# A change to a kernel

A Trainium2 kernel in raw Bass for eight cores. Each change is traced through the code before it is run; then its result is given, and at the end why.

## The inputs

From the reference program:

~~~python
kernel_name = 'mk_sandwich_d1_jaxref_1024_971cbe'
def setup_inputs(seed: int = 0):
    np.random.seed(seed)
    _w = jnp.asarray
    def _L0_attn_setup():
        import jax, jax.numpy as jnp
        import numpy as np
        B, N, D_IN, D_OUT = (4, 2048, 1024, 1024)
        key = jax.random.key(seed)
        k = jax.random.split(key, 6)
        x = jax.random.normal(k[0], (B, N, D_IN), dtype=jnp.float32)
        sc_in = 1.0 / np.sqrt(D_IN)
        sc_out = 1.0 / np.sqrt(D_OUT)
        W_spin = jax.random.uniform(k[1], (D_OUT, D_IN), jnp.float32, -sc_in, sc_in)
        b_spin = jax.random.uniform(k[2], (D_OUT,), jnp.float32, -sc_in, sc_in)
        W_global = jax.random.uniform(k[3], (D_OUT, D_OUT), jnp.float32, -sc_out, sc_out)
        W_J = jax.random.uniform(k[4], (D_OUT, D_OUT), jnp.float32, -sc_out, sc_out)
        beta = jnp.ones((1,), dtype=jnp.float32)
        return {'x': x, 'W_spin': W_spin, 'b_spin': b_spin, 'W_global': W_global, 'W_J': W_J, 'beta': beta}
    _L0_attn_in = _L0_attn_setup()
    def _L0_ffn_setup():
        import jax, jax.numpy as jnp
        import numpy as np
        DIM = 1024
        HIDDEN = 3072
        SCALE = 1.0 / 127.0
        def _dequant(w_int, dtype):
            return w_int.astype(dtype) * jnp.asarray(SCALE, dtype)
        key = jax.random.key(seed)
        k_x, k_g, k_u, k_d = jax.random.split(key, 4)
        x = jax.random.normal(k_x, (4, 2048, DIM), dtype=jnp.float32)
        w_gate = jax.random.randint(k_g, (HIDDEN, DIM), -127, 128, dtype=jnp.int32)
        w_up = jax.random.randint(k_u, (HIDDEN, DIM), -127, 128, dtype=jnp.int32)
        w_down = jax.random.randint(k_d, (DIM, HIDDEN), -127, 128, dtype=jnp.int32)
        return {'x': x, 'w_gate': w_gate, 'w_up': w_up, 'w_down': w_down}
    _L0_ffn_in = _L0_ffn_setup()
    _d = {
        "L0_attn_x": _L0_attn_in["x"],
        "L0_attn_W_spin": _L0_attn_in["W_spin"],
        "L0_attn_b_spin": _L0_attn_in["b_spin"],
        "L0_attn_W_global": _L0_attn_in["W_global"],
        "L0_attn_W_J": _L0_attn_in["W_J"],
        "L0_attn_beta": _L0_attn_in["beta"],
        "L0_ffn_w_gate": _L0_ffn_in["w_gate"],
        "L0_ffn_w_up": _L0_ffn_in["w_up"],
        "L0_ffn_w_down": _L0_ffn_in["w_down"],
    }
    _x0 = _d["L0_attn_x"]
    _d["L0_attn_x"] = jax.random.normal(jax.random.fold_in(jax.random.key(seed), 1), (4, 4096, 1024), dtype=_x0.dtype)
    del _x0
    return _d
~~~

## The kernel

This version passes the check below. Parts that the changes do not touch are left out, as marked.

~~~python
import numpy as np
from contextlib import ExitStack
import concourse.bass as bass
import concourse.mybir as mybir
from concourse.bass_utils import run_bass_kernel_spmd
F32 = mybir.dt.float32
BF16 = mybir.dt.bfloat16
I32 = mybir.dt.int32
AF = mybir.ActivationFunctionType
ALU = mybir.AluOpType
AX = mybir.AxisListType
P = 128
N = 4096
T = 2048
D = 1024
H = 3072
KC = D // P
HC = H // P
NT = N // P
NQ = T // P
NBLK = N // 512
EPS = 1e-5
INV32 = 1.0 / 32.0
INV127 = 1.0 / 127.0
RSQRT_MAGIC = float(0x5F3759DF)
KB = 1024
XSLOTS = 8
XAHEAD = 6
PHASE_A = ([("s", 0, 0), ("s", 1, 0), ("s", 0, 1), ("s", 1, 1)]
# ... lines 30 to 32 left out
DONE = {(kind, b): 4 * pos + 4 for pos, (kind, b, h) in enumerate(PHASE_A)
        if h == 1}
N_GRP = 4 * len(PHASE_A)
NPT = 8
SCALED_BY = "dadaadad"
UNITS = ([(0, 0), (0, 1), (0, 2), (1, 0), (1, 1), (1, 2), (0, 3), (1, 3)]
         + [(hb, tb) for hb in range(2, HC) for tb in range(4)])
N_UNIT = len(UNITS)
LAST_UNIT = {hb: max(n for n, u in enumerate(UNITS) if u[0] == hb)
             for hb in range(HC)}
def build_program():
    nc = bass.Bass("TRN2", target_bir_lowering=False)
    x_d = nc.dram_tensor("x", [N, D], F32, kind="ExternalInput").ap()
    wspT_d = nc.dram_tensor("wspT", [D, D], F32, kind="ExternalInput").ap()
    wjT_d = nc.dram_tensor("wjT", [D, D], F32, kind="ExternalInput").ap()
    wglT_d = nc.dram_tensor("wglT", [D, D], F32, kind="ExternalInput").ap()
    bcol_d = nc.dram_tensor("b_col", [P, KC], F32, kind="ExternalInput").ap()
    beta_d = nc.dram_tensor("beta_col", [P, 1], F32, kind="ExternalInput").ap()
    wg_d = nc.dram_tensor("wg", [HC, P, KC, P], I32, kind="ExternalInput").ap()
    wu_d = nc.dram_tensor("wu", [HC, P, KC, P], I32, kind="ExternalInput").ap()
    wdT_d = nc.dram_tensor("wdT", [H, D], I32, kind="ExternalInput").ap()
    out_d = nc.dram_tensor("out", [T, D], F32, kind="ExternalOutput").ap()
    x1_d = nc.dram_tensor("x1_sc", [T, D], F32, kind="ExternalOutput").ap()
    x_t = x_d.rearrange("(k p) d -> k p d", p=P)
    x1_t = x1_d.rearrange("(k p) d -> k p d", p=P)
    out_t = out_d.rearrange("(k p) d -> k p d", p=P)
# ... lines 59 to 61 left out
    wd_r = wdT_d.rearrange("(c p) d -> p c d", p=P)
    ctx = ExitStack()
    with ctx:
        def sem(name):
            return ctx.enter_context(nc.semaphore(name))
        def sems(name, n):
            return [sem(f"{name}{i}") for i in range(n)]
# ... lines 69 to 77 left out
        d_xn2T = sem("d_xn2T")
        d_xr = sems("d_xr", 2)
        d_x1st = sems("d_x1st", 2)
        d_gu = sems("d_gu", 3)
        d_wd = sem("d_wd")
        d_x1ld = sems("d_x1ld", 4)
        d_out = sems("d_out", 4)
        v_seq = sem("v_seq")
# ... lines 86 to 94 left out
        v_x1 = sem("v_x1")
        v_xn2 = sem("v_xn2")
        v_h = sem("v_h")
        v_var4 = sem("v_var4")
        v_c4 = sem("v_c4")
        v_o = sem("v_o")
        a_h2 = sem("a_h2")
# ... lines 102 to 106 left out
        a_exp = sem("a_exp")
        a_tanh = sem("a_tanh")
        a_silu = sem("a_silu")
        a_sd4 = sem("a_sd4")
        a_out = sem("a_out")
        p_tr = sem("p_tr")
        p_grp = sem("p_grp")
        p_g = sem("p_g")
        p_qk = sem("p_qk")
        p_pv = sem("p_pv")
        p_gate = sem("p_gate")
        p_up = sem("p_up")
        p_dn = sem("p_dn")
        l_sg = sem("l_sg")
        base = (nc.sbuf_base + 31) // 32 * 32
        def at(name, shape, dt, off):
            return nc.alloc_sbuf_tensor_at(name, shape, dt, offset=base + off)
        eT = at("eT", [P, KC, T], BF16, 0)
        xn2T = at("xn2T", [P, KC, T], BF16, 0)
        s_FM = at("s_FM", [P, KC, N], BF16, 32 * KB)
        s_tok = at("s_tok", [P, NT, D], BF16, 96 * KB)
        xs = at("xs", [P, XSLOTS, D], F32, 96 * KB)
# ... lines 129 to 141 left out
        mf_bc = at("mf_bc", [P, KC, P], BF16, 200 * KB)
        xn2 = at("xn2", [P, D], BF16, 202 * KB)
        ident = at("ident", [P, P], BF16, 202 * KB)
        wgu = at("wgu", [P, 3, 2, KC, P], BF16, 32 * KB)
        silu_b = at("silu_b", [P, 2, 512], F32, 44 * KB)
        h_act = at("h_act", [P, HC, T], BF16, 48 * KB)
        wdT = at("wdT_sb", [P, HC, D], BF16, 144 * KB)
        x1b = at("x1b", [P, 4, D], F32, 0)
        ob = at("ob", [P, 4, D], F32, 16 * KB)
        so = [204 * KB]
        def small(name, n):
            t = at(name, [P, n], F32, so[0])
            so[0] += (4 * n + 31) // 32 * 32
            return t
# ... lines 156 to 179 left out
        ps = ctx.enter_context(nc.psum_tensor("ps", [P, 8, 512], F32))
        def bank(i):
            return ps[:, i, :]
        def bank2(i):
            return ps[:, i:i + 2, :].rearrange("p a f -> p (a f)")
        def tbank(i):
            return ps[:, i, :].bitcast(BF16)
        def p_view(q):
            return S_sb[:, q, :].bitcast(BF16)[:, 0:1024]
        def scaled(k):
            e = SCALED_BY[k]
            return ({"d": v_xn, "a": a_xn}[e], SCALED_BY[:k + 1].count(e))
        ND0 = SCALED_BY.count("d")
        def pv_bank(t):
            return 6 if t < NQ - 1 else 2
        block = ctx.enter_context(nc.Block())
        def sync_prog(sp):
            def xn_transpose(k):
                b = k // 4
                sp.wait_ge(v_xn, ND0 + k - NPT + 1)
                if b >= 3:
                    sp.wait_ge(p_grp, DONE[("s", b - 3)])
                sp.dma_start_transpose(
                    out=xnT[b % 3][:, :, (k % 4) * P:(k % 4 + 1) * P],
                    in_=xn[:, k % XSLOTS, :]).then_inc(d_xnT[k % XSLOTS], 16)
# ... lines 205 to 235 left out
            for t in range(NQ + 2):
                u = t - 2
                for q in range(4):
# ... lines 239 to 247 left out
                    if q == 1 and u >= 0:
                        sp.wait_ge(v_xn2, u + 1)
                        sp.wait_ge(p_qk, 4 * (u + 1))
                        sp.dma_start_transpose(
                            out=xn2T[:, :, u * P:(u + 1) * P], in_=xn2[:]
                            ).then_inc(d_xn2T, 16)
            def x1_load(t):
                if t < 4:
                    sp.wait_ge(p_up, N_UNIT)
                    sp.wait_ge(d_x1st[t % 2], 16 * (NQ // 2))
                else:
                    sp.wait_ge(v_o, t - 3)
                sp.dma_start(out=x1b[:, t % 4, :], in_=x1_t[t]
                             ).then_inc(d_x1ld[t % 4], 16)
            for t in range(4):
                x1_load(t)
            for t in range(NQ):
                if t + 4 < NQ:
                    x1_load(t + 4)
                if t < NQ - 1:
                    sp.wait_ge(a_out, t + 1)
                    sp.dma_start(out=out_t[t], in_=ob[:, t % 4, :]
                                 ).then_inc(d_out[t % 4], 16)
            sp.wait_ge(v_o, NQ + 1)
            sp.dma_start(out=out_t[NQ - 1][:, 512:D], in_=ob[:, 3, 512:D]
                         ).then_inc(d_out[3], 16)
            for i in range(4):
                sp.wait_ge(d_out[i], 16 * (NQ // 4) + (16 if i == 3 else 0))
            for i in range(2):
                sp.wait_ge(d_x1st[i], 16 * (NQ // 2))
        def pool_prog(gp):
            gp.dma_start(out=b_col[:], in_=bcol_d).then_inc(d_small, 16)
# ... lines 280 to 301 left out
                             ).then_inc(d_wgl, 16)
            for t in range(2):
                gp.dma_start(out=xr[:, t, :], in_=x_t[t]).then_inc(d_xr[t], 16)
            gp.wait_ge(v_g, 1)
            for t in range(1, NQ + 2):
                if t - 1 < NQ:
                    gp.wait_ge(d_stok[(t - 1) // 8], 128)
                    if t >= 2:
                        gp.wait_ge(a_tanh, t - 1)
                    gp.tensor_tensor(out=sg[:], in0=s_tok[:, t - 1, :],
                                     in1=g_bc[:], op=ALU.add
                                     ).then_inc(l_sg, 1)
                if t == NQ:
                    gp.wait_ge(p_qk, 4 * NQ)
                    gp.wait_ge(d_pT[3], 16 * NQ)
                    for hb in range(3):
                        gp.dma_start(out=wgu[:, hb, 0], in_=wg_d[hb]
                                     ).then_inc(d_gu[hb], 16)
                        gp.dma_start(out=wgu[:, hb, 1], in_=wu_d[hb]
                                     ).then_inc(d_gu[hb], 16)
                u = t - 2
                if u >= 0:
                    gp.wait_ge(v_x1, u + 1)
                    gp.dma_start(out=x1_t[u], in_=xr[:, u % 2, :]
                                 ).then_inc(d_x1st[u % 2], 16)
                    if t < NQ:
                        gp.wait_ge(d_x1st[t % 2], 16 * (t // 2))
                        gp.wait_ge(v_xn2, u + 1)
                        gp.dma_start(out=xr[:, t % 2, :], in_=x_t[t]
                                     ).then_inc(d_xr[t % 2], 16)
            gp.wait_ge(a_tanh, NQ)
            for hb in range(3, HC):
                gp.wait_ge(p_up, LAST_UNIT[hb - 3] + 1)
                gp.dma_start(out=wgu[:, hb % 3, 0], in_=wg_d[hb]
                             ).then_inc(d_gu[hb % 3], 16)
                gp.dma_start(out=wgu[:, hb % 3, 1], in_=wu_d[hb]
                             ).then_inc(d_gu[hb % 3], 16)
                if 6 <= hb < 18 and hb % 2 == 0:
                    i = (hb - 6) // 2
                    gp.dma_start(out=wdT[:, 4 * i:4 * i + 4, :],
                                 in_=wd_r[:, 4 * i:4 * i + 4, :]
                                 ).then_inc(d_wd, 16)
        def pe_prog(pe):
            def tile_transposes(k):
                pe.wait_ge(*scaled(k))
                for j in range(KC):
                    tr = pe.transpose(tbank(k)[:, j * P:(j + 1) * P],
                                      xn[:, k, j * P:(j + 1) * P], ident[:])
                tr.then_inc(p_tr, 1)
# ... lines 351 to 353 left out
            for pos, (kind, b, h) in enumerate(PHASE_A):
                w = wspT if kind == "s" else wjT
                b0 = 4 * (pos % 2)
                def moving(i):
                    if kind == "s":
                        return xnT[b % 3][:, i, :]
                    return s_FM[:, i, b * 512:(b + 1) * 512]
# ... lines 361 to 387 left out
                for c in range(4):
# ... lines 389 to 391 left out
                    for i in range(KC):
                        mm = pe.matmul(bank(b0 + c), w[:, i, o:o + P],
                                       moving(i), start=(i == 0),
                                       stop=(i == KC - 1))
                    mm.then_inc(p_grp, 1)
            def scores(t):
                for q in range(4):
                    n = 4 * t + q
                    slot = n % 3
                    if n < 3:
                        pe.wait_ge(a_ev, N_GRP - 8 + 2 * slot + 2)
                    else:
                        pe.wait_ge(v_sev, n - 2)
                    for half in range(2):
                        m0 = q * 1024 + half * 512
                        for j in range(KC):
                            mm = pe.matmul(bank(2 * slot + half),
                                           eT[:, j, t * P:(t + 1) * P],
                                           s_FM[:, j, m0:m0 + 512],
                                           start=(j == 0), stop=(j == KC - 1))
                    mm.then_inc(p_qk, 1)
            def values(t):
                for q in range(4):
                    if t == 0:
                        pe.wait_ge(d_stok[q], 128)
                        if q == 0:
                            pe.wait_ge(v_g, 1)
                    elif q == 0 and t < NQ - 1:
                        pe.wait_ge(v_z, t)
                    elif q == 0:
                        pe.wait_ge(v_sev, 4 * NQ)
                    pe.wait_ge(d_pT[q], 16 * (t + 1))
                    for nb in range(2):
                        for m in range(8 * q, 8 * q + 8):
                            mm = pe.matmul(bank(pv_bank(t) + nb), pT[:, m, :],
                                           s_tok[:, m, nb * 512:(nb + 1) * 512],
                                           start=(m == 0), stop=(m == NT - 1))
                    mm.then_inc(p_pv, 1)
# ... lines 430 to 433 left out
            for nb in range(2):
                for j in range(KC):
                    mm = pe.matmul(bank(6 + nb), mf_bc[:, j, :],
                                   wglT[:, j, nb * 512:(nb + 1) * 512],
                                   start=(j == 0), stop=(j == KC - 1))
            mm.then_inc(p_g, 1)
            for t in range(1, NQ):
                scores(t)
                values(t - 1)
            values(NQ - 1)
            for n, (hb, tb) in enumerate(UNITS):
                pe.wait_ge(d_gu[hb % 3], 32 * (hb // 3 + 1))
                pe.wait_ge(d_xn2T, 16 * (4 * tb + 4))
                if n < 2:
                    pe.wait_ge(v_sev, 4 * NQ)
                elif n < 4:
                    pe.wait_ge(v_z, NQ)
                else:
                    pe.wait_ge(a_silu, n - 3)
                for j in range(KC):
                    mm = pe.matmul(bank(n % 4), wgu[:, hb % 3, 0, j, :],
                                   xn2T[:, j, tb * 512:(tb + 1) * 512],
                                   start=(j == 0), stop=(j == KC - 1))
                mm.then_inc(p_gate, 1)
                if n >= 4:
                    pe.wait_ge(v_h, n - 3)
                for j in range(KC):
                    mm = pe.matmul(bank(4 + n % 4), wgu[:, hb % 3, 1, j, :],
                                   xn2T[:, j, tb * 512:(tb + 1) * 512],
                                   start=(j == 0), stop=(j == KC - 1))
                mm.then_inc(p_up, 1)
            pe.wait_ge(d_wd, 16 * 6)
            for t in range(NQ):
                slot = t % 4
                if t % 4 == 0:
                    pe.wait_ge(v_h, N_UNIT - 4 + t // 4 + 1)
                if t == 0:
                    pe.wait_ge(a_silu, N_UNIT - 2)
                elif t == 1:
                    pe.wait_ge(a_silu, N_UNIT)
                elif t == 2:
                    pe.wait_ge(v_h, N_UNIT - 2)
                elif t == 3:
                    pe.wait_ge(v_h, N_UNIT)
                else:
                    pe.wait_ge(v_o, t - 3)
                for nb in range(2):
                    for c in range(HC):
                        mm = pe.matmul(bank(2 * slot + nb),
                                       h_act[:, c, t * P:(t + 1) * P],
                                       wdT[:, c, nb * 512:(nb + 1) * 512],
                                       start=(c == 0), stop=(c == HC - 1))
                    mm.then_inc(p_dn, 1)
        def act_prog(s):
            for k in range(XSLOTS):
# ... lines 489 to 493 left out
            def xnT_copy(k):
                s.wait_ge(p_tr, k + 1)
                s.copy(out=xnT[k // 4][:, :, (k % 4) * P:(k % 4 + 1) * P],
                       in_=tbank(k).rearrange("p (j f) -> p j f", f=P)
                       ).then_inc(a_xnT, 1)
            def sqrt0(k):
                s.wait_ge(v_var0, k + 1)
                s.activation(out=sd0[:, k:k + 1],
                             in_=mv0[:, 2 * k + 1:2 * k + 2],
                             func=AF.Sqrt, bias=eps_col[:]).then_inc(a_sd0, 1)
# ... lines 504 to 516 left out
            for pos, (kind, b, h) in enumerate(PHASE_A):
                for c4_ in range(4):
# ... lines 519 to 526 left out
                                                    c * NBLK + b + 1]
                                     ).then_inc(a_ev, 1)
                    else:
                        s.copy(out=eT[:, c, b * 512:(b + 1) * 512],
                               in_=src).then_inc(a_ev, 1)
            for t in range(NQ + 2):
                u = t - 2
# ... lines 534 to 548 left out
            for n in range(N_UNIT):
                s.wait_ge(p_gate, n + 1)
                if n == 0:
                    s.wait_ge(p_qk, 4 * NQ)
                if n >= 2:
                    s.wait_ge(v_h, n - 1)
                s.activation(out=silu_b[:, n % 2, :], in_=bank(n % 4),
                             func=AF.Silu).then_inc(a_silu, 1)
            for t in range(NQ):
                par = t % 2
                s.wait_ge(v_var4, t + 1)
                if t >= 2:
                    s.wait_ge(v_o, t - 1)
                s.activation(out=sd4[:, par:par + 1],
                             in_=mv4[:, 2 * par + 1:2 * par + 2],
                             func=AF.Sqrt, bias=eps_col[:]).then_inc(a_sd4, 1)
                f1 = D if t < NQ - 1 else 512
                s.wait_ge(v_c4, t + 1)
                if t == NQ - 1:
                    s.wait_ge(d_out[3], 16 * (NQ // 4 - 1))
                    s.activation(out=ob[:, 3, 512:D], in_=bank(7),
                                 func=AF.Identity, bias=c4[:, par:par + 1],
                                 scale=r4[:, par:par + 1]).then_inc(a_h2, 1)
                s.wait_ge(v_o, t + 1)
                s.activation(out=ob[:, t % 4, 0:f1], in_=ob[:, t % 4, 0:f1],
                             func=AF.Identity, bias=c4[:, par:par + 1],
                             scale=1.0).then_inc(a_out, 1)
            s.wait_ge(a_out, NQ)
            s.dma_start(out=out_t[NQ - 1][:, 0:512], in_=ob[:, 3, 0:512]
                        ).then_inc(d_out[3], 16)
        def vec_prog(v):
            seq = [0]
            def mark(i):
                i.then_inc(v_seq, 1)
                seq[0] += 1
            def settle():
                v.wait_ge(v_seq, seq[0])
# ... lines 586 to 689 left out
            def row_max(t):
                v.wait_ge(v_sev, 4 * t + 4)
                v.tensor_reduce(out=nmx[:, t % 2:t % 2 + 1],
                                in_=mx[:, 4 * (t % 2):4 * (t % 2) + 4],
                                op=ALU.max, axis=AX.X, negate=True
                                ).then_inc(v_nmax, 1)
# ... lines 696 to 719 left out
            def ln1_stats(u):
                v.wait_ge(a_tanh, u + 1)
                stats(a_bf, 0)
# ... lines 723 to 734 left out
            def ln2_stats(u):
                v.wait_ge(v_x1, u + 1)
                stats(xr[:, u % 2, :], 12)
            def ln2_apply(u):
                rsqrt(nw[:, 9:10], mv[:, 3:4], 127.0 * 127.0, 1)
                if u >= 1:
                    v.wait_ge(d_xn2T, 16 * u)
                v.tensor_scalar(out=xn2[:], in0=xr[:, u % 2, :],
                                scalar1=mv[:, 2:3], scalar2=nw[:, 9:10],
                                op0=ALU.subtract, op1=ALU.mult
                                ).then_inc(v_xn2, 1)
            def h_mul(n):
                hb, tb = UNITS[n]
                v.wait_ge(a_silu, n + 1)
                v.wait_ge(p_up, n + 1)
                v.scalar_tensor_tensor(
                    out=h_act[:, hb, tb * 512:(tb + 1) * 512],
                    in0=silu_b[:, n % 2, :], scalar=INV127,
                    in1=bank(4 + n % 4), op0=ALU.mult, op1=ALU.mult
                    ).then_inc(v_h, 1)
            for t in range(NQ + 1):
                u = t - 2
# ... lines 757 to 785 left out
            ln2_stats(u)
            h_mul(1)
            ln2_apply(u)
            for n in range(2, N_UNIT):
                h_mul(n)
            for t in range(NQ):
                par = t % 2
                slot = t % 4
                o = 24 * par
                v.wait_ge(p_dn, 2 * t + 1)
                v.bn_stats(out=st6[:, o:o + 6], in_=bank(2 * slot))
                v.wait_ge(p_dn, 2 * t + 2)
                mark(v.bn_stats(out=st6[:, o + 6:o + 12],
                                in_=bank(2 * slot + 1)))
                settle()
# ... lines 801 to 813 left out
                v.scalar_tensor_tensor(out=c4[:, par:par + 1],
                                       in0=r4[:, par:par + 1],
                                       scalar=nm4[:, par:par + 1],
                                       in1=c1[:, t:t + 1], op0=ALU.mult,
                                       op1=ALU.add).then_inc(v_c4, 1)
                v.wait_ge(d_x1ld[slot], 16 * (t // 4 + 1))
                if t >= 4:
                    v.wait_ge(d_out[slot], 16 * (t // 4))
                f1 = D if t < NQ - 1 else 512
                v.scalar_tensor_tensor(out=ob[:, slot, 0:f1],
                                       in0=bank2(2 * slot)[:, 0:f1],
                                       scalar=r4[:, par:par + 1],
                                       in1=x1b[:, slot, 0:f1],
                                       op0=ALU.mult, op1=ALU.add
                                       ).then_inc(v_o, 1)
            v.wait_ge(a_h2, 1)
            v.tensor_tensor(out=ob[:, 3, 512:D], in0=ob[:, 3, 512:D],
                            in1=x1b[:, 3, 512:D], op=ALU.add
                            ).then_inc(v_o, 1)
        block.sync(sync_prog)
# ... lines 834 to 838 left out
_NC_CACHE = None
def _get_nc():
    global _NC_CACHE
    if _NC_CACHE is None:
        _NC_CACHE = build_program()
    return _NC_CACHE
# ... lines 845 to 863 left out
    wdT = np.ascontiguousarray(wd.T)
# ... lines 865 to 885 left out
~~~

## The check

Each version is built for the chip and then run in the instruction-level simulator with its race detector on. The run must end, and the outputs must be finite and agree with the reference within bounds. A version can fail by a data race, a semaphore race, a deadlock, NaN or inf, wrong values, a read of memory that it has not written, or a refusal by the build. The simulator fills memory that was never written with NaN and refuses most reads of bytes that still belong to an earlier tile.

## Change 1, to the kernel above

~~~diff
--- before.py
+++ after.py
@@ -35,11 +35,16 @@
 N_GRP = 4 * len(PHASE_A)
 NPT = 8
 SCALED_BY = "dadaadad"
-UNITS = ([(0, 0), (0, 1), (0, 2), (1, 0), (1, 1), (1, 2), (0, 3), (1, 3)]
-         + [(hb, tb) for hb in range(2, HC) for tb in range(4)])
+UNITS = [(0, 0), (1, 0), (0, 1), (1, 1), (0, 2), (1, 2), (0, 3), (1, 3)]
 N_UNIT = len(UNITS)
-LAST_UNIT = {hb: max(n for n, u in enumerate(UNITS) if u[0] == hb)
-             for hb in range(HC)}
+NPAIR = HC // 2
+STEPS = [(p_, q_) for p_ in range(1, NPAIR) for q_ in range(2)]
+N_STEP = len(STEPS)
+PRODUCTS = [(1, 0), (1, 1), (4, 0), (3, 0), (4, 1), (3, 1), (5, 0), (2, 0),
+            (5, 1), (2, 1), (7, 0), (6, 0), (7, 1), (6, 1)]
+NP = len(PRODUCTS)
+def product_done(it, m, gu):
+    return NP * it + PRODUCTS.index((m, gu)) + 1
 def build_program():
     nc = bass.Bass("TRN2", target_bir_lowering=False)
     x_d = nc.dram_tensor("x", [N, D], F32, kind="ExternalInput").ap()
@@ -78,8 +83,8 @@
         d_xn2T = sem("d_xn2T")
         d_xr = sems("d_xr", 2)
         d_x1st = sems("d_x1st", 2)
-        d_gu = sems("d_gu", 3)
-        d_wd = sem("d_wd")
+        d_gu = sems("d_gu", 2)
+        d_wd = sems("d_wd", HC)
         d_x1ld = sems("d_x1ld", 4)
         d_out = sems("d_out", 4)
         v_seq = sem("v_seq")
@@ -95,6 +100,10 @@
         v_x1 = sem("v_x1")
         v_xn2 = sem("v_xn2")
         v_h = sem("v_h")
+        v_u = sem("v_u")
+        v_ws = sem("v_ws")
+        v_c = sem("v_c")
+        v_hs = sem("v_hs")
         v_var4 = sem("v_var4")
         v_c4 = sem("v_c4")
         v_o = sem("v_o")
@@ -107,6 +116,8 @@
         a_exp = sem("a_exp")
         a_tanh = sem("a_tanh")
         a_silu = sem("a_silu")
+        a_cp = sem("a_cp")
+        a_sl = sem("a_sl")
         a_sd4 = sem("a_sd4")
         a_out = sem("a_out")
         p_tr = sem("p_tr")
@@ -116,13 +127,18 @@
         p_pv = sem("p_pv")
         p_gate = sem("p_gate")
         p_up = sem("p_up")
+        p_m = sem("p_m")
         p_dn = sem("p_dn")
         l_sg = sem("l_sg")
+        l_ws = sem("l_ws")
+        l_e = sem("l_e")
         base = (nc.sbuf_base + 31) // 32 * 32
         def at(name, shape, dt, off):
             return nc.alloc_sbuf_tensor_at(name, shape, dt, offset=base + off)
-        eT = at("eT", [P, KC, T], BF16, 0)
-        xn2T = at("xn2T", [P, KC, T], BF16, 0)
+        eT = [at("eT_0", [P, KC, 1024], BF16, 0),
+              at("eT_1", [P, KC, 1024], BF16, 16 * KB)]
+        xn2T = [at("xn2T_0", [P, KC, 1024], BF16, 0),
+                at("xn2T_1", [P, KC, 1024], BF16, 16 * KB)]
         s_FM = at("s_FM", [P, KC, N], BF16, 32 * KB)
         s_tok = at("s_tok", [P, NT, D], BF16, 96 * KB)
         xs = at("xs", [P, XSLOTS, D], F32, 96 * KB)
@@ -142,12 +158,27 @@
         mf_bc = at("mf_bc", [P, KC, P], BF16, 200 * KB)
         xn2 = at("xn2", [P, D], BF16, 202 * KB)
         ident = at("ident", [P, P], BF16, 202 * KB)
-        wgu = at("wgu", [P, 3, 2, KC, P], BF16, 32 * KB)
-        silu_b = at("silu_b", [P, 2, 512], F32, 44 * KB)
-        h_act = at("h_act", [P, HC, T], BF16, 48 * KB)
-        wdT = at("wdT_sb", [P, HC, D], BF16, 144 * KB)
-        x1b = at("x1b", [P, 4, D], F32, 0)
-        ob = at("ob", [P, 4, D], F32, 16 * KB)
+        u_x = [at("u_x0", [P, 3, 4, 512], BF16, 32 * KB),
+               at("u_x1", [P, 3, 4, 512], BF16, 44 * KB)]
+        wraw = [at("wraw0", [P, 2, 2, 1024], BF16, 56 * KB),
+                at("wraw1", [P, 2, 2, 1024], BF16, 70 * KB)]
+        wsum = [at("wsum0", [P, 2, 3, 512], BF16, 64 * KB),
+                at("wsum1", [P, 2, 3, 512], BF16, 78 * KB)]
+        tmp = [at(f"tmp{i}", [P, 512], F32, (84 + 2 * i) * KB)
+               for i in range(6)]
+        t_m1, t_14, t_13 = tmp[0:2], tmp[2:4], tmp[4:6]
+        silu_b = tmp[0:2]
+        h_act = at("h_act", [P, HC, T], BF16, 96 * KB)
+        x1b = at("x1b", [P, 4, D], F32, 16 * KB)
+        ob = [at(f"ob{i}", [P, D], F32, o * KB)
+              for i, o in enumerate((47, 51, 70, 74))]
+        wd_home = ([192 + 2 * i for i in range(6)]
+                   + [56 + 2 * i for i in range(7)]
+                   + [2 * i for i in range(8)]
+                   + [32 + 2 * i for i in range(3)])
+        wdT = [at(f"wdT{c}", [P, D], BF16, wd_home[c] * KB)
+               for c in range(HC)]
+        WD_EARLY, WD_MID = 6, 13
         so = [204 * KB]
         def small(name, n):
             t = at(name, [P, n], F32, so[0])
@@ -184,6 +215,21 @@
             return ps[:, i:i + 2, :].rearrange("p a f -> p (a f)")
         def tbank(i):
             return ps[:, i, :].bitcast(BF16)
+        def tokens(tiles, t):
+            return tiles[t // 8], slice((t % 8) * P, (t % 8 + 1) * P)
+        def w_operand(s_, gu, m):
+            raw, ext = wraw[s_], wsum[s_]
+            return {1: ext[:, gu, 0, :], 2: ext[:, gu, 1, :],
+                    3: raw[:, gu, 0, 0:512], 4: raw[:, gu, 1, 512:1024],
+                    5: ext[:, gu, 2, :], 6: raw[:, gu, 1, 0:512],
+                    7: raw[:, gu, 0, 512:1024]}[m]
+        def x_operand(q, m):
+            xt, u = xn2T[q], u_x[q]
+            return {1: u[:, 0], 2: xt[:, 0:4, 0:512], 3: xt[:, 0:4, 512:1024],
+                    4: xt[:, 4:8, 0:512], 5: xt[:, 4:8, 512:1024],
+                    6: u[:, 1], 7: u[:, 2]}[m]
+        def step_bank(it, gu, w):
+            return 4 * (it % 2) + 2 * gu + w
         def p_view(q):
             return S_sb[:, q, :].bitcast(BF16)[:, 0:1024]
         def scaled(k):
@@ -248,12 +294,13 @@
                     if q == 1 and u >= 0:
                         sp.wait_ge(v_xn2, u + 1)
                         sp.wait_ge(p_qk, 4 * (u + 1))
+                        xt, cols = tokens(xn2T, u)
                         sp.dma_start_transpose(
-                            out=xn2T[:, :, u * P:(u + 1) * P], in_=xn2[:]
+                            out=xt[:, :, cols], in_=xn2[:]
                             ).then_inc(d_xn2T, 16)
             def x1_load(t):
                 if t < 4:
-                    sp.wait_ge(p_up, N_UNIT)
+                    sp.wait_ge(p_m, NP * N_STEP)
                     sp.wait_ge(d_x1st[t % 2], 16 * (NQ // 2))
                 else:
                     sp.wait_ge(v_o, t - 3)
@@ -266,10 +313,10 @@
                     x1_load(t + 4)
                 if t < NQ - 1:
                     sp.wait_ge(a_out, t + 1)
-                    sp.dma_start(out=out_t[t], in_=ob[:, t % 4, :]
+                    sp.dma_start(out=out_t[t], in_=ob[t % 4][:]
                                  ).then_inc(d_out[t % 4], 16)
             sp.wait_ge(v_o, NQ + 1)
-            sp.dma_start(out=out_t[NQ - 1][:, 512:D], in_=ob[:, 3, 512:D]
+            sp.dma_start(out=out_t[NQ - 1][:, 512:D], in_=ob[3][:, 512:D]
                          ).then_inc(d_out[3], 16)
             for i in range(4):
                 sp.wait_ge(d_out[i], 16 * (NQ // 4) + (16 if i == 3 else 0))
@@ -302,6 +349,31 @@
                              ).then_inc(d_wgl, 16)
             for t in range(2):
                 gp.dma_start(out=xr[:, t, :], in_=x_t[t]).then_inc(d_xr[t], 16)
+            def load_pair(p_):
+                s_ = p_ % 2
+                for i in range(2):
+                    for gu, w_d in enumerate((wg_d, wu_d)):
+                        gp.dma_start(
+                            out=wraw[s_][:, gu, i, :].rearrange(
+                                "p (k f) -> p k f", f=P),
+                            in_=w_d[2 * p_ + i]).then_inc(d_gu[s_], 16)
+            def load_wd(c):
+                gp.dma_start(out=wdT[c][:], in_=wd_r[:, c, :]
+                             ).then_inc(d_wd[c], 16)
+            def weight_sum(p_, i):
+                s_ = p_ % 2
+                raw, ext = wraw[s_], wsum[s_]
+                a11, a12 = raw[:, :, 0, 0:512], raw[:, :, 0, 512:1024]
+                a21, a22 = raw[:, :, 1, 0:512], raw[:, :, 1, 512:1024]
+                if i == 0:
+                    gp.wait_ge(d_gu[s_], 64 * (p_ // 2 + 1))
+                    gp.tensor_tensor(out=ext[:, :, 0, :], in0=a11, in1=a22,
+                                     op=ALU.add).then_inc(l_ws, 1)
+                    return
+                gp.wait_ge(v_ws, 2 * p_)
+                out, sub = ((a12, a22), (a21, a11))[i - 1]
+                gp.tensor_tensor(out=out, in0=out, in1=sub, op=ALU.subtract
+                                 ).then_inc(l_ws, 1)
             gp.wait_ge(v_g, 1)
             for t in range(1, NQ + 2):
                 if t - 1 < NQ:
@@ -314,11 +386,8 @@
                 if t == NQ:
                     gp.wait_ge(p_qk, 4 * NQ)
                     gp.wait_ge(d_pT[3], 16 * NQ)
-                    for hb in range(3):
-                        gp.dma_start(out=wgu[:, hb, 0], in_=wg_d[hb]
-                                     ).then_inc(d_gu[hb], 16)
-                        gp.dma_start(out=wgu[:, hb, 1], in_=wu_d[hb]
-                                     ).then_inc(d_gu[hb], 16)
+                    load_pair(0)
+                    load_pair(1)
                 u = t - 2
                 if u >= 0:
                     gp.wait_ge(v_x1, u + 1)
@@ -329,18 +398,45 @@
                         gp.wait_ge(v_xn2, u + 1)
                         gp.dma_start(out=xr[:, t % 2, :], in_=x_t[t]
                                      ).then_inc(d_xr[t % 2], 16)
-            gp.wait_ge(a_tanh, NQ)
-            for hb in range(3, HC):
-                gp.wait_ge(p_up, LAST_UNIT[hb - 3] + 1)
-                gp.dma_start(out=wgu[:, hb % 3, 0], in_=wg_d[hb]
-                             ).then_inc(d_gu[hb % 3], 16)
-                gp.dma_start(out=wgu[:, hb % 3, 1], in_=wu_d[hb]
-                             ).then_inc(d_gu[hb % 3], 16)
-                if 6 <= hb < 18 and hb % 2 == 0:
-                    i = (hb - 6) // 2
-                    gp.dma_start(out=wdT[:, 4 * i:4 * i + 4, :],
-                                 in_=wd_r[:, 4 * i:4 * i + 4, :]
-                                 ).then_inc(d_wd, 16)
+            for i in range(3):
+                weight_sum(1, i)
+            for it, (p_, q) in enumerate(STEPS):
+                nxt = p_ + 1
+                if q == 0 and nxt < NPAIR:
+                    if p_ == 1:
+                        gp.wait_ge(p_up, N_UNIT)
+                    else:
+                        gp.wait_ge(p_m, NP * it)
+                    load_pair(nxt)
+                if (p_, q) == (3, 1):
+                    gp.wait_ge(d_x1st[0], 16 * (NQ // 2))
+                    gp.wait_ge(d_x1st[1], 16 * (NQ // 2))
+                    gp.wait_ge(d_xn2T, 16 * NQ)
+                    for c in range(WD_EARLY):
+                        load_wd(c)
+                if (p_, q) == (NPAIR - 1, 0):
+                    gp.wait_ge(p_m, NP * it)
+                    for c in range(WD_EARLY, WD_MID):
+                        load_wd(c)
+                if (p_, q) == (NPAIR - 1, 1):
+                    gp.wait_ge(p_m, NP * it)
+                    for c in range(WD_MID, HC):
+                        load_wd(c)
+                for gu in range(2):
+                    gp.wait_ge(a_cp, 8 * it + 5 + 2 * gu)
+                    gp.tensor_tensor(out=t_14[gu][:], in0=t_14[gu][:],
+                                     in1=t_m1[gu][:], op=ALU.subtract
+                                     ).then_inc(l_e, 1)
+                    gp.wait_ge(a_cp, 8 * it + 6 + 2 * gu)
+                    gp.wait_ge(l_e, 4 * it + 2 * gu + 1)
+                    gp.tensor_tensor(out=t_13[gu][:], in0=t_13[gu][:],
+                                     in1=t_14[gu][:], op=ALU.add
+                                     ).then_inc(l_e, 1)
+                if nxt < NPAIR and q == 0:
+                    weight_sum(nxt, 0)
+                elif nxt < NPAIR:
+                    weight_sum(nxt, 1)
+                    weight_sum(nxt, 2)
         def pe_prog(pe):
             def tile_transposes(k):
                 pe.wait_ge(*scaled(k))
@@ -395,6 +491,7 @@
                                        stop=(i == KC - 1))
                     mm.then_inc(p_grp, 1)
             def scores(t):
+                e_t, cols = tokens(eT, t)
                 for q in range(4):
                     n = 4 * t + q
                     slot = n % 3
@@ -406,7 +503,7 @@
                         m0 = q * 1024 + half * 512
                         for j in range(KC):
                             mm = pe.matmul(bank(2 * slot + half),
-                                           eT[:, j, t * P:(t + 1) * P],
+                                           e_t[:, j, cols],
                                            s_FM[:, j, m0:m0 + 512],
                                            start=(j == 0), stop=(j == KC - 1))
                     mm.then_inc(p_qk, 1)
@@ -442,7 +539,8 @@
                 values(t - 1)
             values(NQ - 1)
             for n, (hb, tb) in enumerate(UNITS):
-                pe.wait_ge(d_gu[hb % 3], 32 * (hb // 3 + 1))
+                xt = xn2T[tb // 2][:, :, (tb % 2) * 512:(tb % 2 + 1) * 512]
+                pe.wait_ge(d_gu[0], 32 * (hb + 1))
                 pe.wait_ge(d_xn2T, 16 * (4 * tb + 4))
                 if n < 2:
                     pe.wait_ge(v_sev, 4 * NQ)
@@ -451,38 +549,89 @@
                 else:
                     pe.wait_ge(a_silu, n - 3)
                 for j in range(KC):
-                    mm = pe.matmul(bank(n % 4), wgu[:, hb % 3, 0, j, :],
-                                   xn2T[:, j, tb * 512:(tb + 1) * 512],
+                    mm = pe.matmul(bank(n % 4),
+                                   wraw[0][:, 0, hb, j * P:(j + 1) * P],
+                                   xt[:, j, :],
                                    start=(j == 0), stop=(j == KC - 1))
                 mm.then_inc(p_gate, 1)
                 if n >= 4:
                     pe.wait_ge(v_h, n - 3)
                 for j in range(KC):
-                    mm = pe.matmul(bank(4 + n % 4), wgu[:, hb % 3, 1, j, :],
-                                   xn2T[:, j, tb * 512:(tb + 1) * 512],
+                    mm = pe.matmul(bank(4 + n % 4),
+                                   wraw[0][:, 1, hb, j * P:(j + 1) * P],
+                                   xt[:, j, :],
                                    start=(j == 0), stop=(j == KC - 1))
                 mm.then_inc(p_up, 1)
-            pe.wait_ge(d_wd, 16 * 6)
-            for t in range(NQ):
-                slot = t % 4
-                if t % 4 == 0:
-                    pe.wait_ge(v_h, N_UNIT - 4 + t // 4 + 1)
-                if t == 0:
-                    pe.wait_ge(a_silu, N_UNIT - 2)
-                elif t == 1:
-                    pe.wait_ge(a_silu, N_UNIT)
-                elif t == 2:
-                    pe.wait_ge(v_h, N_UNIT - 2)
-                elif t == 3:
-                    pe.wait_ge(v_h, N_UNIT)
-                else:
+            for it, (p_, q) in enumerate(STEPS):
+                s_ = p_ % 2
+                for m, gu in PRODUCTS:
+                    if m == 1 and gu == 0:
+                        pe.wait_ge(d_gu[s_], 64 * (p_ // 2 + 1))
+                        pe.wait_ge(l_ws, 3 * p_ - 2)
+                        if p_ == 1:
+                            pe.wait_ge(v_u, 5 * q + 5)
+                    if m == 1:
+                        if it >= 2 and gu == 0:
+                            pe.wait_ge(a_sl, 4 * (it - 2) + 3)
+                        elif it >= 2:
+                            pe.wait_ge(v_hs, 4 * (it - 2) + 3)
+                        elif it == 1:
+                            pe.wait_ge(v_h, N_UNIT)
+                        else:
+                            pe.wait_ge(a_silu, (5, 7)[gu])
+                    elif m == 4:
+                        pe.wait_ge(a_cp, 8 * it + 1 + 2 * gu)
+                    elif m == 3:
+                        pe.wait_ge(a_cp, 8 * it + 2 + 2 * gu)
+                    elif m == 5:
+                        pe.wait_ge(a_cp, 8 * it + 5 + 2 * gu)
+                        pe.wait_ge(v_ws, 2 * p_)
+                    elif m == 2:
+                        pe.wait_ge(a_cp, 8 * it + 6 + 2 * gu)
+                    elif m == 7:
+                        pe.wait_ge(v_c, 4 * it + 1 + 2 * gu)
+                        pe.wait_ge(l_ws, 3 * p_ - 1)
+                    else:
+                        pe.wait_ge(v_c, 4 * it + 2 + 2 * gu)
+                        pe.wait_ge(l_ws, 3 * p_)
+                    w, xo = w_operand(s_, gu, m), x_operand(q, m)
+                    dst = bank(step_bank(it, gu, 0 if m in (1, 4, 5, 7)
+                                         else 1))
+                    for j in range(4):
+                        if m == 1:
+                            mm = pe.matmul(dst, w[:, j * P:(j + 1) * P],
+                                           xo[:, j, :], start=(j == 0),
+                                           stop=(j == 3))
+                        else:
+                            mm = pe.matmul(dst, w[:, j * P:(j + 1) * P],
+                                           xo[:, j, :], start=False,
+                                           stop=(j == 3),
+                                           skip_group_check=True)
+                    mm.then_inc(p_m, 1)
+            def down(t, nb, c):
+                return pe.matmul(bank(2 * (t % 4) + nb),
+                                 h_act[:, c, t * P:(t + 1) * P],
+                                 wdT[c][:, nb * 512:(nb + 1) * 512],
+                                 start=(c == 0), stop=(c == HC - 1))
+            pe.wait_ge(v_h, N_UNIT)
+            pe.wait_ge(a_sl, 4 * (N_STEP - 1))
+            pe.wait_ge(v_hs, 4 * (N_STEP - 1))
+            for c in range(HC):
+                pe.wait_ge(d_wd[c], 16)
+                for t in range(2):
+                    for nb in range(2):
+                        mm = down(t, nb, c)
+                        if c == HC - 1:
+                            mm.then_inc(p_dn, 1)
+            for t in range(2, NQ):
+                if t == 2:
+                    pe.wait_ge(a_sl, 4 * N_STEP)
+                    pe.wait_ge(v_hs, 4 * N_STEP)
+                elif t >= 4:
                     pe.wait_ge(v_o, t - 3)
                 for nb in range(2):
                     for c in range(HC):
-                        mm = pe.matmul(bank(2 * slot + nb),
-                                       h_act[:, c, t * P:(t + 1) * P],
-                                       wdT[:, c, nb * 512:(nb + 1) * 512],
-                                       start=(c == 0), stop=(c == HC - 1))
+                        mm = down(t, nb, c)
                     mm.then_inc(p_dn, 1)
         def act_prog(s):
             for k in range(XSLOTS):
@@ -527,7 +676,8 @@
                                                     c * NBLK + b + 1]
                                      ).then_inc(a_ev, 1)
                     else:
-                        s.copy(out=eT[:, c, b * 512:(b + 1) * 512],
+                        s.copy(out=eT[b // 2][:, c, (b % 2) * 512:
+                                              (b % 2 + 1) * 512],
                                in_=src).then_inc(a_ev, 1)
             for t in range(NQ + 2):
                 u = t - 2
@@ -552,8 +702,45 @@
                     s.wait_ge(p_qk, 4 * NQ)
                 if n >= 2:
                     s.wait_ge(v_h, n - 1)
-                s.activation(out=silu_b[:, n % 2, :], in_=bank(n % 4),
+                s.activation(out=silu_b[n % 2][:], in_=bank(n % 4),
                              func=AF.Silu).then_inc(a_silu, 1)
+            for it in range(N_STEP):
+                n0 = 8 * it
+                zg, wg_, zu, wu_ = [bank(step_bank(it, gu, w))
+                                    for gu in range(2) for w in range(2)]
+                s.wait_ge(p_m, product_done(it, 1, 0))
+                if it == 1:
+                    s.wait_ge(v_h, N_UNIT)
+                s.copy(out=wg_, in_=zg).then_inc(a_cp, 1)
+                s.wait_ge(a_cp, n0 + 1)
+                if it == 0:
+                    s.wait_ge(v_h, N_UNIT)
+                else:
+                    s.wait_ge(v_hs, 4 * it - 1)
+                s.copy(out=t_m1[0][:], in_=wg_).then_inc(a_cp, 1)
+                s.wait_ge(p_m, product_done(it, 1, 1))
+                if it >= 2:
+                    s.wait_ge(v_hs, 4 * (it - 1))
+                s.copy(out=wu_, in_=zu).then_inc(a_cp, 1)
+                s.wait_ge(a_cp, n0 + 3)
+                if it >= 1:
+                    s.wait_ge(v_hs, 4 * it)
+                s.copy(out=t_m1[1][:], in_=wu_).then_inc(a_cp, 1)
+                for gu, (z, w) in enumerate(((zg, wg_), (zu, wu_))):
+                    s.wait_ge(p_m, product_done(it, 4, gu))
+                    s.copy(out=t_14[gu][:], in_=z).then_inc(a_cp, 1)
+                    s.wait_ge(p_m, product_done(it, 3, gu))
+                    s.copy(out=t_13[gu][:], in_=w).then_inc(a_cp, 1)
+                for i, t_ in enumerate((t_14[0], t_13[0])):
+                    s.wait_ge(v_c, 4 * it + i + 1)
+                    s.activation(out=t_[:], in_=t_[:], func=AF.Silu
+                                 ).then_inc(a_sl, 1)
+                for i, (t_, z, m) in enumerate(((t_m1[0], zg, 7),
+                                                (t_m1[1], wg_, 6))):
+                    s.wait_ge(p_m, product_done(it, m, 0))
+                    s.wait_ge(l_e, 4 * it + 2 * i + 1)
+                    s.activation(out=t_[:], in_=z, func=AF.Silu
+                                 ).then_inc(a_sl, 1)
             for t in range(NQ):
                 par = t % 2
                 s.wait_ge(v_var4, t + 1)
@@ -566,15 +753,15 @@
                 s.wait_ge(v_c4, t + 1)
                 if t == NQ - 1:
                     s.wait_ge(d_out[3], 16 * (NQ // 4 - 1))
-                    s.activation(out=ob[:, 3, 512:D], in_=bank(7),
+                    s.activation(out=ob[3][:, 512:D], in_=bank(7),
                                  func=AF.Identity, bias=c4[:, par:par + 1],
                                  scale=r4[:, par:par + 1]).then_inc(a_h2, 1)
                 s.wait_ge(v_o, t + 1)
-                s.activation(out=ob[:, t % 4, 0:f1], in_=ob[:, t % 4, 0:f1],
+                s.activation(out=ob[t % 4][:, 0:f1], in_=ob[t % 4][:, 0:f1],
                              func=AF.Identity, bias=c4[:, par:par + 1],
                              scale=1.0).then_inc(a_out, 1)
             s.wait_ge(a_out, NQ)
-            s.dma_start(out=out_t[NQ - 1][:, 0:512], in_=ob[:, 3, 0:512]
+            s.dma_start(out=out_t[NQ - 1][:, 0:512], in_=ob[3][:, 0:512]
                         ).then_inc(d_out[3], 16)
         def vec_prog(v):
             seq = [0]
@@ -749,7 +936,7 @@
                 v.wait_ge(p_up, n + 1)
                 v.scalar_tensor_tensor(
                     out=h_act[:, hb, tb * 512:(tb + 1) * 512],
-                    in0=silu_b[:, n % 2, :], scalar=INV127,
+                    in0=silu_b[n % 2][:], scalar=INV127,
                     in1=bank(4 + n % 4), op0=ALU.mult, op1=ALU.mult
                     ).then_inc(v_h, 1)
             for t in range(NQ + 1):
@@ -786,15 +973,84 @@
             ln2_stats(u)
             h_mul(1)
             ln2_apply(u)
-            for n in range(2, N_UNIT):
-                h_mul(n)
+            def x_sum(q, i):
+                xt, u_ = xn2T[q], u_x[q]
+                b11, b12 = xt[:, 0:4, 0:512], xt[:, 0:4, 512:1024]
+                b21, b22 = xt[:, 4:8, 0:512], xt[:, 4:8, 512:1024]
+                v.wait_ge(d_xn2T, 16 * (8 * q + 8))
+                if i >= 3:
+                    v.wait_ge(p_up, 4 * q + 4)
+                out, in0, in1, op = ((u_[:, 0], b11, b22, ALU.add),
+                                     (u_[:, 1], b11, b12, ALU.add),
+                                     (u_[:, 2], b21, b22, ALU.add),
+                                     (b21, b21, b11, ALU.subtract),
+                                     (b12, b12, b22, ALU.subtract))[i]
+                v.tensor_tensor(out=out, in0=in0, in1=in1, op=op
+                                ).then_inc(v_u, 1)
+            def weight_sums(p_):
+                s_ = p_ % 2
+                v.wait_ge(d_gu[s_], 64 * (p_ // 2 + 1))
+                for i, h in ((1, 1), (2, 0)):
+                    v.scalar_tensor_tensor(
+                        out=wsum[s_][:, :, i, :],
+                        in0=wraw[s_][:, :, h, 0:512], scalar=-1.0,
+                        in1=wraw[s_][:, :, h, 512:1024],
+                        op0=ALU.mult, op1=ALU.subtract).then_inc(v_ws, 1)
+            v.wait_ge(p_qk, 4 * NQ)
+            h_mul(2)
+            x_sum(0, 0)
+            h_mul(3)
+            x_sum(0, 1)
+            h_mul(4)
+            x_sum(0, 2)
+            weight_sums(1)
+            h_mul(5)
+            x_sum(0, 3)
+            h_mul(6)
+            x_sum(0, 4)
+            h_mul(7)
+            v.wait_ge(v_u, 5)
+            for i in range(5):
+                x_sum(1, i)
+            def hidden(it, h, tb, gate, up):
+                p_, q = STEPS[it]
+                v.scalar_tensor_tensor(
+                    out=h_act[:, 2 * p_ + h,
+                              (2 * q + tb) * 512:(2 * q + tb + 1) * 512],
+                    in0=gate, scalar=INV127, in1=up, op0=ALU.mult,
+                    op1=ALU.mult).then_inc(v_hs, 1)
+            for it, (p_, q) in enumerate(STEPS):
+                for gu in range(2):
+                    v.wait_ge(l_e, 4 * it + 2 * gu + 2)
+                    v.wait_ge(p_m, product_done(it, 5, gu))
+                    v.tensor_tensor(out=t_14[gu][:], in0=t_13[gu][:],
+                                    in1=bank(step_bank(it, gu, 0)),
+                                    op=ALU.subtract).then_inc(v_c, 1)
+                    v.wait_ge(p_m, product_done(it, 2, gu))
+                    v.wait_ge(v_c, 4 * it + 2 * gu + 1)
+                    v.tensor_tensor(out=t_13[gu][:], in0=t_13[gu][:],
+                                    in1=bank(step_bank(it, gu, 1)),
+                                    op=ALU.subtract).then_inc(v_c, 1)
+                v.wait_ge(v_c, 4 * it + 4)
+                v.wait_ge(a_sl, 4 * it + 1)
+                hidden(it, 0, 1, t_14[0][:], t_14[1][:])
+                v.wait_ge(a_sl, 4 * it + 2)
+                hidden(it, 1, 0, t_13[0][:], t_13[1][:])
+                v.wait_ge(a_sl, 4 * it + 3)
+                v.wait_ge(p_m, product_done(it, 7, 1))
+                hidden(it, 0, 0, t_m1[0][:], bank(step_bank(it, 1, 0)))
+                v.wait_ge(a_sl, 4 * it + 4)
+                v.wait_ge(p_m, product_done(it, 6, 1))
+                hidden(it, 1, 1, t_m1[1][:], bank(step_bank(it, 1, 1)))
+                if q == 0 and p_ + 1 < NPAIR:
+                    weight_sums(p_ + 1)
             for t in range(NQ):
                 par = t % 2
                 slot = t % 4
                 o = 24 * par
-                v.wait_ge(p_dn, 2 * t + 1)
+                v.wait_ge(p_dn, 4 if t < 2 else 2 * t + 1)
                 v.bn_stats(out=st6[:, o:o + 6], in_=bank(2 * slot))
-                v.wait_ge(p_dn, 2 * t + 2)
+                v.wait_ge(p_dn, 4 if t < 2 else 2 * t + 2)
                 mark(v.bn_stats(out=st6[:, o + 6:o + 12],
                                 in_=bank(2 * slot + 1)))
                 settle()
@@ -820,14 +1076,14 @@
                 if t >= 4:
                     v.wait_ge(d_out[slot], 16 * (t // 4))
                 f1 = D if t < NQ - 1 else 512
-                v.scalar_tensor_tensor(out=ob[:, slot, 0:f1],
+                v.scalar_tensor_tensor(out=ob[slot][:, 0:f1],
                                        in0=bank2(2 * slot)[:, 0:f1],
                                        scalar=r4[:, par:par + 1],
                                        in1=x1b[:, slot, 0:f1],
                                        op0=ALU.mult, op1=ALU.add
                                        ).then_inc(v_o, 1)
             v.wait_ge(a_h2, 1)
-            v.tensor_tensor(out=ob[:, 3, 512:D], in0=ob[:, 3, 512:D],
+            v.tensor_tensor(out=ob[3][:, 512:D], in0=ob[3][:, 512:D],
                             in1=x1b[:, 3, 512:D], op=ALU.add
                             ).then_inc(v_o, 1)
         block.sync(sync_prog)
~~~

### Trace

1. The hunks, in the diff's order:
- `UNITS` shrinks to 8; `STEPS`, `PRODUCTS` and `product_done` are new.
- `d_gu` goes from three semaphores to two; `d_wd` becomes 24; `v_u`, `v_ws`, `v_c`, `v_hs`, `a_cp`, `a_sl`, `p_m`, `l_ws`, `l_e` are new.
- SBUF: `eT` and `xn2T` are split; `u_x`, `wraw`, `wsum`, `tmp` are new; `h_act` moves to 96 KB; `x1b`, `ob` and `wdT` get new homes.
- Helpers `tokens`, `w_operand`, `x_operand`, `step_bank`.
- Sync: split transpose target, `x1_load` gated by `p_m`, new `ob` indexing.
- Pool: `load_pair`, `load_wd`, `weight_sum`, the step loop.
- PE: 8 units, 22 steps of 14 products, `down`.
- ACT: seed copies in PSUM, temporaries, silu. Vector: `x_sum`, `weight_sums`, combinations, `hidden`. The tail waits `p_dn` at 4 for t < 2.

2. Is the algebra right? Let A be the weights and B the activations. `zg` takes M1, then M4, then -M5 (`wsum` plane 2 is -a11-a12), then M7. The second bank is seeded with M1, then takes M3, -M2, M6. Pool makes `t_14` = (M1+M4)-M1 = M4 and `t_13` = M1+M3+M4. Vector makes `t_14` = `t_13`-(M1+M4-M5) = M3+M5, and `t_13` = `t_13`-(M1+M3-M2) = M2+M4. These are C12 and C21, stored by `hidden(it, 0, 1, ...)` and `hidden(it, 1, 0, ...)`. The final banks are C11 = M1+M4-M5+M7 and C22 = M1-M2+M3+M6. The in-place operands give a12-a22, a21-a11, b21-b11 and b12-b22, each used by its own product. The values agree.

3. Does a product with `start=False` add onto the ACT seed? The Trainium skill's PSUM page says that ACT writes leave the written-bits alone. At it=0 the seeded banks are 1 and 3; units 1 and 3, then 5 and 7, wrote all 512 columns and 128 partitions there. At it=1 they are banks 5 and 7, filled by the up matmuls. The `start=True` of product 1 touches only banks 0, 2, 4, 6. The bits stay set, so the sum accumulates.

4. Space, in KB: `u_x` 32-44 and 44-56 (3·4·512·2 = 12); `wraw0` 56-64, `wsum0` 64-70, `wraw1` 70-78, `wsum1` 78-84; `tmp` 84-96; `h_act` 96-192. Nothing overlaps among those live in the step loop. `wd_home` has 6+7+8+3 = 24 entries. Early ones fill 192-204 after all `d_x1st` and `d_xn2T`. Middle ones fill 56-70 once pair 10 (slot 0) is finished, by `gp.wait_ge(p_m, NP * it)`. The last fill 0-16 and 32-38 after step (11, 0), when `xn2T[0]` and `u_x[0]` have no reader. `ob` at 47-55 and 70-78 is written after `p_dn` 4, later than every product. Some names in 160-200 KB are in left-out declarations, so they are not judged.

5. Do the PSUM banks collide? At it=0, bank 0 waits `a_silu` 5 (unit 4) and bank 2 waits 7 (unit 6). At it=1 `v_h` 8 frees banks 4-7. At it=2, bank 0 waits `a_sl` 3, the silu that read `zg` at it=0; bank 2 waits `v_hs` 3. Product 4 waits `a_cp` 8it+1 or +3, after the seed copy read Z; product 3 waits +2 or +4, after W was copied out. Products 5 and 2 wait +5 to +8. Products 7 and 6 wait `v_c`. At the last step, it=21, banks 4-7 are used; `down` for t=0 and 1 uses banks 0-3 after `a_sl` 84 and `v_hs` 84, which cover it=20. Closed.

6. Are the temporaries reused too early? `t_m1[0]` at step it waits `v_hs` 4it-1, after its `hidden` read. `t_m1[1]` waits 4it. Its silu overwrite waits `l_e` 4it+3, after Pool read it; the other waits 4it+1. `t_14` copies follow the `v_hs` 4it wait on the same queue. Pool's second operation waits for its first by `l_e`. Every reuse has a wait.

7. Are the in-place sums safe? `x_sum(0, 3)` waits `p_up` 4, when the four units of tb 0 and 1 have read `xn2T[0]`; q=1 waits 8. Pool's `weight_sum(p_, 1)` waits `v_ws` 2p, after Vector has read the raw halves. The refill of slot 0 by pair 2 waits `p_up` 8 and pair 3 waits `p_m` 28. No cycle appears: units need only silu and `v_h`, and `x_sum` waits only for earlier PE work.

8. Now the weight loads. For pair 0, `load_pair` runs `for i in range(2): for gu, w_d in ...`, each ending `.then_inc(d_gu[s_], 16)`. Four DMAs are thus issued back to back on `d_gu[0]`: gate 0, up 0, gate 1, up 1, total 64, with no wait between. Pair 1 adds its 64 to `d_gu[1]`, waited for only at 64. The PE reads pair 0 under `pe.wait_ge(d_gu[0], 32 * (hb + 1))`. Unit 0 has hb=0, so it waits for 32 while 64 may be in flight. Unit 1 has hb=1 and waits for the whole 64.

9. Can 32 be reached without the first two DMAs being complete? The Trainium skill's DMA page says a DMA's 16 engines finish independently, that two in flight sharing a semaphore can fill each other's count, and that DMAs on one queue are not ordered. For example 12 from gate 0, 12 from up 0 and 8 from gate 1 make 32. Unit 0 then reads `wraw[0][:, 0, 0, ...]` with parts not landed.

10. Does another wait close this? Unit 0 also waits `d_xn2T` 64 and `v_sev` 64, from transposes and Vector; neither passes through a wait on `d_gu[0]`. The earlier PE instructions do not wait on it either. The first Pool wait on a weight semaphore is on `d_gu[1]`, in `weight_sum(1, 0)`, and Vector's first is the same. In the kernel before, each hb had its own `d_gu[hb]` with two DMAs and a wait for the full 32, so no partial count existed. The mixed count stays open.

11. Later waits on `d_gu` are multiples of 64 and each next pair is issued after its slot's PE use, so every later count is whole. `d_wd[c]` has one DMA each with a wait of 16.

12. Forecast: algebra, bits, banks and temporaries hold on the printed lines. The unclosed place is unit 0's wait for 32 on `d_gu[0]`, which increments of four unordered DMAs can meet. It would be reported as a semaphore race at that wait, ahead of the data race on `wraw0` that it implies. The remaining chance of passing is that the detector takes one queue's increments as ordered.

Verdict before the run: it fails with a semaphore race (chance of passing: 17 in 100).

### Result

The version failed with a semaphore race.

~~~text
SemaphoreRace: PE (I-4365) waits for semaphore $147 d_gu0 >= 32, which can be met by Pool (I-764) (incremented it to 16), Pool (I-765) (incremented it to 32) and also by Pool (I-766) (incremented it to 48), Pool (I-767) (incremented it to 64): on hardware the wait may pass after either.
~~~

## Trying a fix

Steps 8 to 10 found this fault. `d_gu0` is `d_gu[0]`: I-764 to I-767 are pair 0's four DMAs, and I-4365 is unit 0's wait, since only hb=0 gives 32. Waiting for the whole 64 closes it; the other printed `d_gu` waits already use multiples of 64.

~~~diff
--- before.py
+++ after.py
@@ -541,5 +541,5 @@
             for n, (hb, tb) in enumerate(UNITS):
                 xt = xn2T[tb // 2][:, :, (tb % 2) * 512:(tb % 2 + 1) * 512]
-                pe.wait_ge(d_gu[0], 32 * (hb + 1))
+                pe.wait_ge(d_gu[0], 64)
                 pe.wait_ge(d_xn2T, 16 * (4 * tb + 4))
                 if n < 2:
~~~

64 needs every increment of `load_pair(0)`. Its four DMAs are issued with no wait between them, so the longer wait adds no cycle. Pair 2 adds to `d_gu[0]` only after `p_up` 8, thus after the PE wait. No tile, count or space changes. The remaining risk is a second race or a numerical fault that the early stop hid in the 22 steps or the tail, or a clash with a left-out declaration; the printed waits recount as closed. Chance of passing: 83 in 100.

The patched version passed the check.

The run confirms that a wait for the whole 64 removes the reported race and that no second fault stops the check; the patched version was not run on a chip. The patch cures the fault but orders more than needed. Unit 0 reads only `wraw[0][:, :, 0]`, yet now waits for the two loads of half 1 as well, so it gives up their possible overlap with unit 0. No other printed `d_gu` wait needs mending. That hb=0 gives 32 does not alone name unit 0, since units 2, 4 and 6 have hb=0 too; their waits follow unit 1's wait for 64 on the same queue, so only unit 0's can be the one reported.

## Why change 1 failed

The deciding rule is on the Trainium skill's DMA page: a DMA's engines finish independently, and DMAs in flight that share a semaphore can fill each other's count. Of the waits on that semaphore, only one for the full total of such DMAs says that any one of them has landed.

In the first passing kernel, hb 0 to 2 each had their own `d_gu[hb]`, waited for in full. A chip would be harmed by the change too: unit 0 could read stale bytes of `wraw[0]`. This was not run.

The trace in hindsight. The forecast before the run was right, decided by steps 8 and 9 (12+12+8=32).

Step 7 is false at "units need only silu and `v_h`": units also wait for `d_gu[0]`, `d_xn2T`, and `v_sev` or `v_z` when n < 4. It is also false at "`x_sum` waits only for earlier PE work", since each call waits `d_xn2T`, 128 for q=0. So its no-cycle claim was not fully argued.

Step 10 is false at "each hb had its own `d_gu[hb]`": the 24 values shared three semaphores, and refills waited for `p_up`.

Step 11 is false at "Later waits on `d_gu` are multiples of 64": in the failing version units 2, 4 and 6 have hb=0 and ask for 32 again. They do no further harm, because unit 1, earlier on the same queue, has already waited for the whole 64. In the patched version all eight units ask for 64.

Step 4 left declarations out of view unjudged. The patched version keeps the algebra, banks and temporaries of the change, and its pass settles them for this checker only.

To carry over. When several DMAs are put on one semaphore, check that a wait which guards one of them asks for the full total of those that can be in flight at that wait, with the counts of the earlier ones included; a wait for part of that total does not say which transfer landed. A DMA ordered after the wait, or after the increments that the wait counts, need not be counted.
